# A change to a kernel

A Trainium2 kernel in raw Bass. Each change is traced through the code before it is run; then its result is given, and at the end why.

## The inputs

From the reference program:

~~~python
kernel_name = 'mk_gnn_ffn_d2_gnn_r16_ba2c1b'
~~~

The reference program's inputs, by name, type and shape:

~~~text
x: float32 [3125, 512]
src: int32 [50000]
dst: int32 [50000]
L0_gnn_Ws: float32 [8, 512, 64]
L0_gnn_Wb: float32 [8, 64]
L0_gnn_a_w: float32 [8, 128]
L0_gnn_a_b: float32 [8]
L0_ffn_Wr: float32 [512, 8]
L0_ffn_W1: float32 [8, 512, 128]
L0_ffn_b1: float32 [8, 128]
L0_ffn_W2: float32 [8, 128, 512]
L0_ffn_b2: float32 [8, 512]
L1_gnn_W_l: float32 [512, 512]
L1_gnn_W_r: float32 [512, 512]
L1_gnn_b: float32 [512]
L1_ffn_gate_w: float32 [64, 512]
L1_ffn_w1: float32 [64, 512, 256]
L1_ffn_w3: float32 [64, 512, 256]
L1_ffn_w2: float32 [64, 256, 512]
L1_ffn_sw1: float32 [512, 512]
L1_ffn_sw3: float32 [512, 512]
L1_ffn_sw2: float32 [512, 512]
~~~

## The kernel

This version passes the check below. Parts that the changes do not touch are left out, as marked.

~~~python
from contextlib import ExitStack
import numpy as np
import concourse.bass as bass
from concourse import mybir
ALU = mybir.AluOpType
ACT = mybir.ActivationFunctionType
AX = mybir.AxisListType
F32 = mybir.dt.float32
BF16 = mybir.dt.bfloat16
I32 = mybir.dt.int32
U32 = mybir.dt.uint32
ds = bass.ds
P = 128
# ... lines 14 to 16 left out
NT = -(-N // P)
# ... lines 18 to 34 left out
E0, F0, CAP0 = 8, 128, 256
# ... lines 36 to 40 left out
def pairs(eng, count, body):
    for u in range(2):
        body(u, 0, u)
    with eng.Fori(1, count // 2) as k:
        for u in range(2):
            body(k * 2 + u, k, u)
    if count % 2:
        body(count - 1, count // 2, 0)
def skewed(eng, count, skew, body, unroll=2, total=None):
# ... lines 50 to 52 left out
    turns = count // unroll if total is None else total
# ... lines 54 to 56 left out
    if total is None:
        for n in range(turns * unroll, count + skew):
# ... lines 59 to 64 left out
def within(n, count):
    return not isinstance(n, int) or 0 <= n < count
# ... lines 67 to 86 left out
    def sb(self, name, shape, dt=F32):
        return self.ctx.enter_context(self.nc.sbuf_tensor(f"{self.name}_{name}", shape, dt))
# ... lines 89 to 131 left out
        ch, vv = Chain(v, self.stat, n * 2), self.nc.vector
# ... lines 133 to 137 left out
        ch, vv = Chain(v, self.inv, n), self.nc.vector
# ... lines 139 to 146 left out
def build(nc, a, out, stop):
# ... lines 148 to 150 left out
    esrc = dram("esrc", [NSUP, SUP * P], I32)
    edst = dram("edst", [NSUP + 2, SUP * P], I32)
    xmid = dram("xmid", [NP, D])
    tab1 = dram("tab1", [NP, D + E0])
    sid = dram("sid", [E0, CAP0], I32)
# ... lines 156 to 159 left out
    with ExitStack() as top:
        sb = lambda name, shape, dt=F32: top.enter_context(nc.sbuf_tensor(name, shape, dt))
        K = Shared()
        K.ident = sb("ident", [P, P])
        K.iota = sb("iota", [P, P])
        K.ones = sb("ones", [P, P])
        K.part = sb("part", [P, 1])
        K.src = sb("src_of_item", [P, NIT * SUP], I32)
        K.rel = sb("rel_of_item", [P, NIT * SUP])
        K.blk = sb("blk_of_item", [1, NIT], I32)
        K.junk = sb("junk", [P, D])
        K.xsup = sb("xsup", [1, NX], I32)
        K.rdeg = sb("rdeg", [P, NT, 1])
        K.score = sb("score", [P, NT, 2 * H0])
# ... lines 174 to 187 left out
        K.mv = sb("ln_mv3", [P, NT, 2])
# ... lines 189 to 193 left out
        K.slot = sb("slot_of_item", [P, NI1], I32)
        K.ovf = sb("ovf", [1, P], I32)
        K.nov = sb("nov", [1, 1], I32)
        K.pair = sb("pair_slot", [P, NT, TOP], I32)
        K.gate = sb("pair_gate", [P, NT, TOP])
# ... lines 199 to 204 left out
def phase_first(nc, K, a, tabs, esrc, edst, w, wb, xnT):
    with Phase(nc, "fi") as p:
# ... lines 207 to 215 left out
        pad = p.sb("pad", [1, 3, SUP * P], I32)
        rowi = p.sb("rowi", [ER, 2, EC * P], I32)
        rowf = p.sb("rowf", [ER, 2, EC * P])
        xst = p.sb("xst", [NX, 2])
        xsti = p.sb("xsti", [NX, 4], I32)
        xi = p.sb("xi", [NX, 2, SUP * P], I32)
# ... lines 222 to 225 left out
        b0i = p.sb("b0i", [1, 2, NSUP], I32)
# ... lines 227 to 260 left out
        def _(g):
# ... lines 262 to 281 left out
            pairs(g, NT, save)
# ... lines 283 to 301 left out
        def _(c):
# ... lines 303 to 305 left out
            c.dma_start(flat(esrc)[E:ESLOT].unsqueeze(0), pad[:, 0, 0:ESLOT - E]).then_inc(edge, 16)
            c.dma_start(flat(edst)[0:SUP * P].unsqueeze(0), pad[:, 2, :]).then_inc(edge, 16)
            c.dma_start(flat(edst)[SUP * P + E:SUP * P + ESLOT].unsqueeze(0),
                        pad[:, 1, 0:ESLOT - E]).then_inc(edge, 16)
            c.dma_start(flat(edst)[SUP * P + ESLOT:].unsqueeze(0), pad[:, 2, :]).then_inc(edge, 16)
# ... lines 311 to 313 left out
            with nc.allow_non_contiguous_dma(reason="one word per super tile"):
# ... lines 315 to 335 left out
        def _(t):
# ... lines 337 to 344 left out
            tens.matmul(psY, K.ones[0:1, :], b0f[:, 0], start=True, stop=True)
            tens.matmul(psL, K.ones[0:1, 0:NX], b0f[:, 1], start=True, stop=True).then_inc(tdone, 1)
# ... lines 347 to 372 left out
        def _(v):
            vv = nc.vector
            nc.vector.memset(K.ones[:], 1.0).then_inc(consts, 1)
# ... lines 376 to 379 left out
            for kt in range(KT + 1):
                src = w[:, kt, 0:D] if kt < KT else wb[:]
                dst = w[:, kt, D:D + 2 * H0] if kt < KT else ctmp[:]
                wc(vv.tensor_tensor(prod[:, kt % 2], src.rearrange("p (h d) -> p h d", h=H0).unsqueeze(1)
                                    .to_broadcast([P, 2, H0, HD]), halves, ALU.mult))
                wc(vv.tensor_reduce(dst, prod[:, kt % 2].rearrange("p t h d -> p (t h) d"), AX.X, ALU.add))
# ... lines 386 to 395 left out
            vv.tensor_scalar(b0f[:, 0], b0f[:, 0], float(P), None, ALU.mult).then_inc(conv, 1)
# ... lines 397 to 409 left out
            vv.tensor_tensor(K.rel[:, 0:NET].rearrange("p (s h) -> p s h", h=SUP),
                             dstT[:].rearrange("p (s h) -> p s h", h=SUP),
                             psY.unsqueeze(2).to_broadcast([P, NSUP, SUP]), ALU.subtract)
# ... lines 413 to 430 left out
            ch(vv.tensor_scalar(xbad[:], xf[:, 1, 0:1], xlow[:], float(FAR), ALU.is_ge, ALU.mult))
# ... lines 432 to 437 left out
def phase_scores(nc, K, tab0, tabs, edst, w, wb, xnT, ex):
    LW = EC * P
    with Phase(nc, "sc") as p:
# ... lines 441 to 448 left out
        di = p.sb("di", [ER, 3, LW], I32)
# ... lines 450 to 487 left out
        def _(s):
# ... lines 489 to 494 left out
            pairs(s, NT, store)
# ... lines 496 to 505 left out
        def _(t):
# ... lines 507 to 537 left out
            pairs(t, NT, project)
# ... lines 539 to 562 left out
        def _(c_):
# ... lines 564 to 569 left out
            pairs(c_, NIT, copy)
# ... lines 571 to 574 left out
            pairs(c_, NT, fetch)
# ... lines 576 to 580 left out
        def _(v):
# ... lines 582 to 590 left out
            for d in range(2):
                vv.tensor_tensor_scan(rev(cum[:, d, :], d), rev(pen[:, d, :], d), rev(pen[:, d, :], d), 0.0,
                                      ALU.add, ALU.min)
                ins = vv.tensor_reduce(cin[:, d, 0:1], pen[:, d], AX.X, ALU.min)
# ... lines 595 to 597 left out
            vv.tensor_copy(pent[:], cin[:, :, 0:1].to_broadcast([ER, 2, H0])).then_inc(penr, 1)
# ... lines 599 to 622 left out
            pairs(v, NT, keep)
# ... lines 624 to 664 left out
def phase_aggregate(nc, K, name, table, ex, acc, a=None, own=None):
    with Phase(nc, name) as p:
# ... lines 667 to 809 left out
        def _(v):
# ... lines 811 to 813 left out
            def prep(n, k, q):
# ... lines 815 to 817 left out
                if ex is not None:
                    v.wait_ge(got[q], k * 32 + 32)
                    for h in range(SUP):
                        rows = G[:, q, h, 0:HV * HD].rearrange("p (h d) -> p h d", h=HV)
                        w = ex[:, ds(n * SUP + h, 1), 0:HV].rearrange("p o h -> p (o h)").unsqueeze(2)
                        ins = vv.tensor_tensor(rows, rows, w.to_broadcast([P, HV, HD]), ALU.mult)
# ... lines 824 to 867 left out
def phase_attend(nc, K, a, acc, xmid, tab1, lg):
    with Phase(nc, "at") as p:
# ... lines 870 to 901 left out
                    s.dma_start(xmid[ds(m * P, P), :], x1[:, qm, :]).then_inc(sx[qm], 16)
            skewed(s, NT, 3, step, XB)
            for q in range(XB):
                s.wait_ge(sx[q], 16 * ((NT + XB - 1 - q) // XB))
        @b.scalar
        def _(c):
            def step(n, k, q):
                u = q % 2
                if within(n, NT):
                    ln.scalar(c, n, u)
                m, km, qm = back(n, k, q, 1, XB)
                um = qm % 2
                if within(m, NT):
                    c.wait_ge(ln.ready, m + 1)
                    wait(c, turned, m - XB + 1)
                    wait(c, sn[qm], km * 16)
                    nc.scalar.activation(xn[:, qm, :], x1[:, qm, :], ACT.Identity, bias=ln.offset(um),
                                         scale=ln.scale(um)).then_inc(normed, 1)
                m = n - 2
                if within(m, NT):
                    c.wait_ge(normed, m + 1)
                    c.dma_start(tab1[ds(m * P, P), 0:D], xn[:, (q - 2) % XB, :]).then_inc(sn[(q - 2) % XB], 16)
                    c.wait_ge(turned, m + 1)
                    wait(c, prod, m - 1)
                    nc.scalar.activation(xnT[:, u, :], psT[u][:], ACT.Copy).then_inc(copied, 1)
            skewed(c, NT, 2, step, XB)
            for q in range(XB):
                c.wait_ge(sn[q], 16 * ((NT + XB - 1 - q) // XB))
        @b.tensor
        def _(t):
            t.wait_ge(wl, 16)
            def step(n, k, q):
                u = q % 2
                if within(n, NT):
                    t.wait_ge(normed, n + 1)
                    wait(t, copied, n - 1)
                    for kt in range(KT):
                        ins = nc.tensor.transpose(psT[u][:, kt * P:(kt + 1) * P], xn[:, q, kt * P:(kt + 1) * P], K.ident[:])
                    ins.then_inc(turned, 1)
                m, um = n - 1, 1 - u
                if within(m, NT):
                    t.wait_ge(copied, m + 1)
                    wait(t, read, m - 1)
                    for kt in range(KT):
                        ins = nc.tensor.matmul(psL[um][:, 0:E0], xnT[:, um, kt * P:(kt + 1) * P], wr[:, kt, :],
                                               start=(kt == 0), stop=(kt == KT - 1))
                    ins.then_inc(prod, 1)
            skewed(t, NT, 1, step, XB)
        @b.vector
        def _(v):
            vv = nc.vector
            d = Chain(v, dch)
            d(vv.tensor_scalar(den[:], acc[:, :, D:D + H0], 1e-30, None, ALU.max))
            d(vv.reciprocal(den[:], den[:]))
            d(vv.tensor_scalar(K.rdeg[:], acc[:, :, D + H0:D + EXW], 1.0, None, ALU.max))
            d(vv.reciprocal(K.rdeg[:], K.rdeg[:]))
            def step(n, k, q):
                u = q % 2
                if within(n, NT):
                    o = x1[:, q, :]
                    wait(v, sx[q], k * 16)
                    wait(v, normed, n - XB + 1)
                    vv.tensor_tensor(o.rearrange("p (h d) -> p h d", h=H0),
                                     acc[:, ds(n, 1), 0:D].rearrange("p o (h d) -> p (o h) d", h=H0),
                                     den[:, ds(n, 1), :].rearrange("p o h -> p (o h)").unsqueeze(2)
                                     .to_broadcast([P, H0, HD]), ALU.mult).then_inc(mean, 1)
                    v.wait_ge(xl[q], k * 16 + 16)
                    v.wait_ge(mean, n + 1)
                    vv.tensor_tensor(o, o, xt[:, q, :], ALU.add).then_inc(summed, 1)
                    v.wait_ge(summed, n + 1)
                    ln.stats(v, n, u, o)
                m = n - 1
                if within(m, NT):
                    ln.finish(v, m, 1 - u, normed)
                m, um = n - 4, u
                if within(m, NT):
                    v.wait_ge(prod, m + 1)
                    vv.tensor_scalar(lg[:, ds(m, 1), :].rearrange("p o e -> p (o e)"), psL[um][:, 0:E0], 0.0, None,
                                     ALU.add).then_inc(read, 1)
            skewed(v, NT, 4, step, XB)
# ... lines 982 to 987 stand in the diff
        pv = p.sb("pv", [P, 1])
        v_ = p.sb("v", [P, NT, E0])
        m8 = p.sb("m8", [P, E0])
        m1 = p.sb("m1", [E0, 1])
# ... lines 992 to 1000 stand in the diff
        tot = p.sb("tot", [P, NT, E0])
        inc = p.sb("inc", [P, NT, E0])
        rank = p.sb("rank", [P, NT, E0])
        zero = p.sb("zero", [P, NT])
        tri = p.sb("tri", [P, P])
        ri = p.sb("ri", [P, 3, NT, E0], I32)
        rf = p.sb("rf", [P, 2, NT, E0])
        tio = p.sb("tio", [P, NT])
        oa = p.sb("oa", [P, W, S], BF16)
        ob = p.sb("ob", [P, W, 2, S], BF16)
        obm = p.sb("obm", [P, W, S], BF16)
        idf = p.sb("idf", [S, E0, S])
        idi = p.sb("idi", [S, E0, S], I32)
        ps = [p.ps(f"ps{u}", [P, D]) for u in range(4)]
        psC = [p.ps(f"psC{u}", [P, D]) for u in range(2)]
        g1 = p.sem("g1"); vch = p.sem("vch"); tv = p.sem("tv"); vt = p.sem("vt"); ex = p.sem("ex"); xe = p.sem("xe")
        lc = p.sem("lc"); cs = p.sem("cs"); cd = p.sem("cd"); dd = p.sem("dd"); st = p.sem("st")
        b = p.block(K.counted)
        @b.gpsimd
        def _(g):
            nc.gpsimd.affine_select(out=tri[:], in_=K.ones[:], compare_op=ALU.is_gt, fill=0.0, base=0,
                                    pattern=[[1, P]], channel_multiplier=-1).then_inc(g1, 1)
            nc.gpsimd.iota(tio[:], [[1, NT]], base=0, channel_multiplier=0,
                           allow_small_or_imprecise_dtypes=True).then_inc(g1, 1)
        @b.sync
        def _(s):
            s.wait_ge(dd, 1)
            s.dma_start(tab1[:, D:D + E0].rearrange("(t p) e -> p t e", p=P), v_[:]).then_inc(st, 16)
            s.wait_ge(dd, 2)
            s.dma_start(sid.rearrange("e (a b) -> a e b", b=S), idi[:]).then_inc(st, 16)
            s.wait_ge(st, 32)
        @b.scalar
        def _(c):
            c.wait_ge(ex, 1)
            nc.scalar.activation(v_[:], v_[:], ACT.Exp).then_inc(xe, 1)
        flat = lambda t: t[:].rearrange("p t e -> p (t e)")
        @b.tensor
        def _(t):
            tens = nc.tensor
            t.wait_ge(tv, 1)
            tens.transpose(ps[0][0:E0, 0:P], m8[:], K.ident[:]).then_inc(vt, 1)
            t.wait_ge(tv, 2)
            tens.matmul(ps[1][:, 0:E0], K.ones[0:E0, :], dg[:], start=True, stop=True).then_inc(vt, 1)
            t.wait_ge(tv, 3)
# ... lines 1045 to 1052 stand in the diff
            tens.matmul(ps[1][:, 0:W], tri[:], flat(hit), start=True, stop=True)
            tens.matmul(ps[2][:, 0:W], K.ones[:], flat(hit), start=True, stop=True).then_inc(vt, 1)
            t.wait_ge(tv, 5)
            tens.matmul(ps[1][:, 0:W], tri[:], flat(hit), start=True, stop=True)
            tens.matmul(ps[2][:, 0:W], K.ones[:], flat(hit), start=True, stop=True).then_inc(vt, 1)
            t.wait_ge(tv, 6)
            for e in range(E0):
                for k in range(NT):
                    ins = tens.matmul(ps[3][0:S, e * 2 * S:(e + 1) * 2 * S], oa[:, k * E0 + e, :],
                                      ob[:, k * E0 + e, :, :].rearrange("p a b -> p (a b)"),
                                      start=(k == 0), stop=(k == NT - 1))
            ins.then_inc(vt, 1)
        @b.vector
        def _(v):
            vv = nc.vector
            ch = Chain(v, vch)
            eh = lambda t: t[:].rearrange("p t e -> p e t")
            bc = lambda t: t.unsqueeze(1).to_broadcast([P, NT, E0])
            v.wait_ge(g1, 2)
            ch(vv.tensor_reduce(pv[:], K.ident[:, 0:TAIL], AX.X, ALU.add))
            ch(vv.memset(zero[:], 0.0))
            lastl = lg[:, NT - 1, :]
            ch(vv.tensor_scalar(lastl, lastl, pv[:], None, ALU.mult))
            ch(vv.tensor_scalar(rank[:, 0, 0:1], pv[:], BIG, -BIG, ALU.mult, ALU.add))
            ch(vv.tensor_scalar(lastl, lastl, rank[:, 0, 0:1], None, ALU.add))
            vv.tensor_reduce(m8[:], eh(lg), AX.X, ALU.max).then_inc(tv, 1)
            v.wait_ge(vt, 1)
            ch(vv.tensor_reduce(m1[:], ps[0][0:E0, 0:P], AX.X, ALU.max))
            vv.tensor_scalar(dg[:], K.ident[0:E0, 0:E0], m1[:], None, ALU.mult).then_inc(tv, 1)
            v.wait_ge(vt, 2)
            vv.tensor_tensor(v_[:], lg[:], bc(ps[1][:, 0:E0]), ALU.subtract).then_inc(ex, 1)
            v.wait_ge(xe, 1)
            vv.tensor_reduce(rs[:], eh(v_), AX.X, ALU.add).then_inc(tv, 1)
            v.wait_ge(vt, 3)
            ch(vv.reciprocal(need[:], ps[2][:, 0:E0]))
            vv.tensor_tensor(v_[:], v_[:], bc(need[:]), ALU.mult).then_inc(dd, 1)
            v.wait_ge(st, 16)
# ... lines 1090 to 1106 stand in the diff
            vv.tensor_reduce(m8[:], eh(gt), AX.X, ALU.add).then_inc(tv, 1)
            def ranks():
                ch(vv.tensor_copy(flat(tot), ps[2][:, 0:W]))
                for e in range(E0):
                    ins = vv.tensor_tensor_scan(inc[:, :, e], tot[:, :, e], zero[:], 0.0, ALU.add, ALU.add)
                ch(ins)
                ch(vv.tensor_tensor(inc[:], inc[:], tot[:], ALU.subtract))
                ch(vv.tensor_tensor(flat(rank), flat(inc), ps[1][:, 0:W], ALU.add))
            v.wait_ge(vt, 4)
            ch(vv.tensor_scalar(need[:], ps[0][:, 0:E0], -1.0, float(CAP0), ALU.mult, ALU.add))
            ranks()
            ch(vv.tensor_tensor(rank[:], rank[:], bc(need[:]), ALU.is_lt))
            ch(vv.tensor_tensor(hit[:], hit[:], rank[:], ALU.mult))
            vv.tensor_tensor(hit[:], hit[:], gt[:], ALU.add).then_inc(tv, 1)
            v.wait_ge(vt, 5)
            ranks()
            ch(vv.tensor_copy(ri[:, 0], rank[:]))
            ch(vv.tensor_single_scalar(ri[:, 1], ri[:, 0], 4, ALU.arith_shift_right))
            ch(vv.tensor_single_scalar(ri[:, 2], ri[:, 0], S - 1, ALU.bitwise_and))
            ch(vv.tensor_copy(rf[:], ri[:, 1:3]))
            ch(vv.tensor_scalar(gt[:], hit[:], -1000.0, 1000.0, ALU.mult, ALU.add))
            ch(vv.tensor_tensor(rf[:, 0], rf[:, 0], gt[:], ALU.add))
            io = K.iota[:, 0:S].unsqueeze(1).to_broadcast([P, W, S])
            for j, o in ((0, oa), (1, obm)):
                ch(vv.tensor_tensor(o[:], io, rf[:, j].rearrange("p t e -> p (t e)").unsqueeze(2).to_broadcast([P, W, S]),
                                    ALU.is_equal))
            ch(vv.tensor_scalar(ob[:, :, 0, :], obm[:], K.part[:], None, ALU.mult))
            vv.tensor_tensor(ob[:, :, 1, :].rearrange("p (t e) s -> p t e s", e=E0),
                             obm[:].rearrange("p (t e) s -> p t e s", e=E0),
                             tio[:].unsqueeze(2).unsqueeze(3).to_broadcast([P, NT, E0, S]), ALU.mult).then_inc(tv, 1)
            v.wait_ge(vt, 6)
            r = ps[3][0:S, 0:E0 * 2 * S].rearrange("a (e w b) -> a e w b", w=2, b=S)
            ch(vv.tensor_scalar(idf[:], r[:, :, 1, :], float(P), None, ALU.mult))
            ch(vv.tensor_tensor(idf[:], idf[:], r[:, :, 0, :], ALU.add))
            vv.tensor_copy(idi[:], idf[:]).then_inc(dd, 1)
def phase_experts0(nc, K, a, tab1, sid, xmid):
    HC = CAP0 // P
    NJ = E0 * HC
    R = D + E0
    with Phase(nc, "e0") as p:
        ix = p.sb("ix", [P, NJ], I32)
        g = p.sb("g", [P, NJ, R])
        w1 = p.sb("w1", [P, E0, KT, F0])
        w2 = p.sb("w2", [F0, E0, D])
        b1 = p.sb("b1", [F0, E0])
        b2 = p.sb("b2", [P, E0, D])
        xT = p.sb("xT", [P, 2, KT, CAP0])
        hT = p.sb("hT", [F0, 2, CAP0])
        y = p.sb("y", [P, 2, HC, D])
        psT = [p.ps(f"psT{u}", [P, D]) for u in range(4)]
        psH = [p.ps(f"psH{u}", [P, D]) for u in range(2)]
        psY = [p.ps(f"psY{u}", [P, D]) for u in range(2)]
        il = p.sem("il"); wl = [p.sem(f"wl{e}") for e in range(E0)]; cl = p.sem("cl"); got = [p.gather_sem(f"got{e}") for e in range(E0)]; turned = p.sem("turned"); cop = p.sem("cop")
        hd = p.sem("hd"); act = p.sem("act"); yd = p.sem("yd"); yb = p.sem("yb"); yr = p.sem("yr"); sca = p.gather_sem("sca")
        b = p.block(K.counted)
        @b.sync
        def _(s):
            with nc.allow_non_contiguous_dma(reason="slot tokens to one per partition"):
                s.dma_start(ix[:], sid.rearrange("e (c p) -> p (e c)", p=P)).then_inc(il, 16)
            s.dma_start(w1[:, 0], a["L0_ffn_W1"][0].rearrange("(kt p) f -> p kt f", p=P)).then_inc(wl[0], 16)
            s.dma_start(w2[:, 0], a["L0_ffn_W2"][0]).then_inc(wl[0], 16)
            with nc.allow_non_contiguous_dma(reason="biases to one per partition"):
                s.dma_start(b1[:], a["L0_ffn_b1"].rearrange("e f -> f e")).then_inc(cl, 16)
            s.dma_start(b2[:].rearrange("p e d -> p (e d)"),
                        a["L0_ffn_b2"].rearrange("e d -> (e d)").partition_broadcast(P)).then_inc(cl, 16)
            for e in range(1, E0):
                s.dma_start(w1[:, e], a["L0_ffn_W1"][e].rearrange("(kt p) f -> p kt f", p=P)).then_inc(wl[e], 16)
                s.dma_start(w2[:, e], a["L0_ffn_W2"][e]).then_inc(wl[e], 16)
        @b.gpsimd
        def _(q):
            q.wait_ge(il, 16)
            for j in range(NJ):
                q.indirect_dma_start(g[:, j, :], None, tab1,
                                     bass.IndirectOffsetOnAxis(ix[:, j:j + 1], 0)).then_inc(got[j // HC], 16)
            for e in range(E0):
                q.wait_ge(yr, HC * (e + 1))
                if e:
                    q.wait_ge(sca, 16 * HC * e)
                for c in range(HC):
                    j = e * HC + c
# ... lines 1187 to 1190 left out
        def _(t):
            tens = nc.tensor
            for e in range(E0):
# ... lines 1194 to 1204 left out
                for kt in range(KT):
                    ins = tens.matmul(psH[u][:, 0:CAP0], w1[:, e, kt, :], xT[:, u, kt, :],
# ... lines 1207 to 1214 left out
        def _(c_):
            for e in range(E0):
# ... lines 1217 to 1226 left out
                nc.scalar.activation(hT[:, u, :], psH[u][:, 0:CAP0], ACT.Gelu, bias=b1[:, e:e + 1]).then_inc(act, 1)
# ... lines 1228 to 1539 left out
def phase_route1(nc, K, sc):
# ... lines 1541 to 1543 left out
    with Phase(nc, "r1") as p:
# ... lines 1545 to 1556 left out
        ni = p.sb("ni", [P, 2, E1], I32)
# ... lines 1558 to 1563 left out
        qi = p.sb("qi", [P, 3, NT, TOP], I32)
# ... lines 1565 to 1583 left out
        def _(g):
            nc.gpsimd.affine_select(out=tri[:], in_=K.ones[:], compare_op=ALU.is_gt, fill=0.0, base=0,
# ... lines 1586 to 1589 left out
        def _(t):
            tens = nc.tensor
            t.wait_ge(g1, 2)
            for c in range(CH):
# ... lines 1594 to 1596 left out
                tens.matmul(ps[1][:, 0:TC * E1], K.ones[:], cols, start=True, stop=True).then_inc(vt, 1)
# ... lines 1598 to 1615 left out
        def _(v):
# ... lines 1617 to 1629 left out
            ch(vv.tensor_tensor(ok[:], top[:, :, 0:TOP], den[:].to_broadcast([P, NT, TOP]), ALU.mult))
            ch(vv.tensor_reduce(pv[:], K.ident[:, 0:TAIL], AX.X, ALU.add))
            ch(vv.tensor_scalar(pv[:], pv[:], -1000.0, 1000.0, ALU.mult, ALU.add))
            ch(vv.tensor_scalar(exf[:, NT - 1, :], exf[:, NT - 1, :], pv[:], None, ALU.add))
            io = K.iota[:, 0:E1].unsqueeze(1).to_broadcast([P, NT, E1])
            for k in range(TOP):
                ins = vv.tensor_tensor(oh[:, k], io, exf[:, :, k:k + 1].to_broadcast([P, NT, E1]), ALU.is_equal)
# ... lines 1637 to 1649 left out
            ch(vv.tensor_scalar(n_e[:], inc[:, :, NT - 1], float(CAP1), None, ALU.min))
# ... lines 1651 to 1658 left out
            ch(vv.tensor_scalar(ovx[0:1, 0:1], ovi[0:1, E1 - 1:E1], float(E1 - 1), None, ALU.add))
# ... lines 1660 to 1663 left out
            ch(vv.tensor_reduce(oq[:], zero[:], AX.X, ALU.add))
            vv.tensor_scalar(oq[:], oq[:], float(E1 - 1), None, ALU.min).then_inc(tv, 1)
            v.wait_ge(vt, CH + 1)
            ch(vv.tensor_copy(K.ovf[:], ps[2][0:1, 0:P]))
            for k in range(TOP):
                ch(vv.tensor_tensor(both[:], oh[:, k], within[:], ALU.mult))
                ch(vv.tensor_reduce(pos[:, :, k], both[:], AX.X, ALU.add))
                ch(vv.tensor_tensor(both[:], oh[:, k], ovx[:].unsqueeze(1).to_broadcast([P, NT, E1]), ALU.mult))
                ch(vv.tensor_reduce(ovb[:, :, k], both[:], AX.X, ALU.add))
            ch(vv.tensor_copy(qi[:, 0], pos[:]))
            ch(vv.tensor_single_scalar(qi[:, 1], qi[:, 0], 7, ALU.arith_shift_right))
            ch(vv.tensor_single_scalar(qi[:, 2], qi[:, 0], P - 1, ALU.bitwise_and))
            ch(vv.tensor_copy(qf[:], qi[:, 1:3]))
            ch(vv.tensor_scalar(far[:], qf[:, 0], 0.5, None, ALU.is_gt))
            ch(vv.tensor_tensor(tmp[:], qf[:, 0], ovb[:], ALU.add))
            ch(vv.tensor_scalar(tmp[:], tmp[:], float(E1 - 1), None, ALU.add))
# ... lines 1680 to 1682 left out
            ch(vv.tensor_scalar(valid[:], pos[:], float(CAP1), None, ALU.is_lt))
            ch(vv.tensor_scalar(tmp[:], item[:], float(P), None, ALU.mult))
            ch(vv.tensor_tensor(tmp[:], tmp[:], qf[:, 1], ALU.add))
            ch(vv.tensor_tensor(tmp[:], tmp[:], valid[:], ALU.mult))
            ch(vv.tensor_scalar(tmp[:], tmp[:], float(NI1 * P - 1), None, ALU.min))
# ... lines 1688 to 1701 left out
            pairs(v, NT * TOP, pairo)
            v.wait_ge(om, NT * TOP)
            ch(vv.tensor_scalar(idf[:], psI[0:NI1, P:2 * P], float(P), None, ALU.mult))
# ... lines 1705 to 1707 left out
def phase_experts1(nc, K, a, tab3, ys):
    NW = 4
    FT = F1 // P
    with Phase(nc, "e1") as p:
# ... lines 1712 to 1730 left out
        up = p.sem("up")
# ... lines 1732 to 1761 left out
        def load(s, n, k, q, e):
            wait(s, up, n - NW + 1)
# ... lines 1764 to 1793 left out
        def _(t):
            tens = nc.tensor
            def step(n, k, q):
                u = q % 2
                m, km, qm = prev(n, k, q, 1)
                if n_ok(n, q, 1):
# ... lines 1800 to 1806 left out
                    ins.then_inc(up, 1)
# ... lines 1808 to 1830 left out
        def _(c):
            def step(n, k, q):
                m, km, qm = prev(n, k, q, 1)
                um = qm % 2
                if n_ok(n, q, 1):
                    c.wait_ge(up, m + 1)
# ... lines 1837 to 1844 left out
                if n_ok(n, q, 0):
                    u = q % 2
                    c.wait_ge(turned, n + 1)
                    wait(c, up, n - 1)
# ... lines 1849 to 1936 left out
~~~

## The check

Each version is built for the chip and then run in the instruction-level simulator with its race detector on. The run must end, and the outputs must be finite and agree with the reference within bounds. A version can fail by a data race, a semaphore race, a deadlock, NaN or inf, wrong values, a read of memory that it has not written, or a refusal by the build. The simulator fills memory that was never written with NaN and refuses most reads of bytes that still belong to an earlier tile. The race detector takes semaphore waits and drains, with what follows from them, as order. Queue order serves between TensorE's matmuls and transposes, except in the row-tile case below; on another engine it does not order a compute instruction's write after an earlier compute instruction's read, whatever the distance. It also counts as data races, when nothing orders them, two engines on one PSUM bank and 32-partition quadrant, reads included; two matmuls from different row tiles of one tiling mode into one bank and quadrant; and two Pool instructions in which different Q7 cores both read or both write the same 16 partitions, the cores being counted from each operand's start partition. A wait on an engine's compute instruction covers its earlier compute instructions. Most reads of SBUF or PSUM bytes last written under another tensor's name are refused, padding included.

## Change 1, to the kernel above

~~~diff
--- before.py
+++ after.py
@@ -982,6 +982,8 @@
             v.wait_ge(read, NT)
 def phase_route0(nc, K, lg, tab1, sid):
     BITS = 30
+    STEPS = BITS // 2
+    NC = 3
     W = NT * E0
     S = 16
     with Phase(nc, "r0") as p:
@@ -992,9 +994,13 @@
         dg = p.sb("dg", [E0, E0])
         rs = p.sb("rs", [P, E0])
         thr = p.sb("thr", [P, E0], I32)
-        cand = p.sb("cand", [P, E0], I32)
-        bit = p.sb("bit", [P, 1], I32)
-        msk = p.sb("msk", [P, E0], I32)
+        cand = p.sb("cand", [P, NC, E0], I32)
+        inc_ = p.sb("inc_", [P, NC, E0], I32)
+        bit = p.sb("bit", [P, 1])
+        msk = p.sb("msk", [P, E0, NC])
+        up = p.sb("up", [P, E0], I32)
+        hits = p.sb("hits", [P, NC, NT, E0])
+        cnt = p.sb("cnt", [P, NC, E0])
         hit = p.sb("hit", [P, NT, E0])
         gt = p.sb("gt", [P, NT, E0])
         need = p.sb("need", [P, E0])
@@ -1045,8 +1051,9 @@
             tens.matmul(ps[2][:, 0:E0], K.ones[:], rs[:], start=True, stop=True).then_inc(vt, 1)
             def count(n, k, u):
                 t.wait_ge(cs, n + 1)
-                tens.matmul(psC[u][:, 0:E0], K.ones[:], m8[:], start=True, stop=True).then_inc(cd, 1)
-            pairs(t, BITS, count)
+                tens.matmul(psC[u][:, 0:NC * E0], K.ones[:], cnt[:].rearrange("p c e -> p (c e)"), start=True,
+                            stop=True).then_inc(cd, 1)
+            pairs(t, STEPS, count)
             t.wait_ge(tv, 4)
             t.wait_ge(g1, 2)
             tens.matmul(ps[0][:, 0:E0], K.ones[:], m8[:], start=True, stop=True)
@@ -1090,17 +1097,24 @@
             ch(vv.tensor_scalar(v_[:, NT - 1, :], v_[:, NT - 1, :], pv[:], None, ALU.add))
             ch(vv.tensor_scalar(v_[:, NT - 1, :], v_[:, NT - 1, :], 1.0, None, ALU.subtract))
             ch(vv.memset(thr[:], 0))
-            ch(vv.memset(bit[:], 1 << (BITS - 1)))
+            ch(vv.memset(bit[:], float(1 << (BITS - 2))))
+            for c in range(NC):
+                ins = vv.memset(inc_[:, c, :], (c + 1) << (BITS - 2))
+            ch(ins)
             def step(n, k, u):
                 c = Chain(v, lc, n * 5)
-                c(vv.tensor_tensor(cand[:], thr[:], bit[:].to_broadcast([P, E0]), ALU.bitwise_or))
-                c(vv.tensor_tensor(hit[:], v_[:], bc(cand[:].bitcast(F32)), ALU.is_ge))
-                vv.tensor_reduce(m8[:], eh(hit), AX.X, ALU.add).then_inc(cs, 1)
+                c(vv.tensor_tensor(cand[:], thr[:].unsqueeze(1).to_broadcast([P, NC, E0]), inc_[:], ALU.bitwise_or))
+                c(vv.tensor_tensor(hits[:], v_[:].unsqueeze(1).to_broadcast([P, NC, NT, E0]),
+                                   cand[:].bitcast(F32).unsqueeze(2).to_broadcast([P, NC, NT, E0]), ALU.is_ge))
+                vv.tensor_reduce(cnt[:], hits[:].rearrange("p c t e -> p c e t"), AX.X, ALU.add).then_inc(cs, 1)
+                vv.tensor_single_scalar(inc_[:], inc_[:], 2, ALU.logical_shift_right)
                 v.wait_ge(cd, n + 1)
-                c(vv.tensor_scalar(msk[:], psC[u][:, 0:E0], CAP0 - 0.5, -1.0, ALU.is_gt, ALU.mult))
-                c(vv.scalar_tensor_tensor(thr[:], msk[:], bit[:], thr[:], ALU.bitwise_and, ALU.bitwise_or))
-                c(vv.tensor_single_scalar(bit[:], bit[:], 1, ALU.logical_shift_right))
-            pairs(v, BITS, step)
+                c(vv.tensor_scalar(msk[:], psC[u][:, 0:NC * E0].rearrange("p (c e) -> p e c", c=NC), CAP0 - 0.5, bit[:],
+                                   ALU.is_gt, ALU.mult))
+                vv.tensor_scalar(bit[:], bit[:], 0.25, None, ALU.mult)
+                c(vv.tensor_reduce(up[:], msk[:], AX.X, ALU.add))
+                c(vv.tensor_tensor(thr[:], thr[:], up[:], ALU.bitwise_or))
+            pairs(v, STEPS, step)
             tf = bc(thr[:].bitcast(F32))
             ch(vv.tensor_tensor(gt[:], v_[:], tf, ALU.is_gt))
             ch(vv.tensor_tensor(hit[:], v_[:], tf, ALU.is_equal))
~~~

### Trace

1. The hunks, in order.
- Constants: `STEPS = BITS // 2` is 15, and `NC = 3`.
- Buffers: `cand` becomes [P,3,E0] I32. New are `inc_` [P,3,E0] I32, `up` [P,E0] I32, `hits` [P,3,NT,E0] F32 and `cnt` [P,3,E0] F32. `bit` turns F32, and `msk` turns F32 [P,E0,3].
- TensorE: `count` multiplies `cnt` into `psC[u][:, 0:24]`, 15 times instead of 30; semaphores `cs` and `cd`.
- VectorE start: `bit` is set to 2^28, and `inc_` by three memsets.
- VectorE loop: `step` is rewritten with two unchained updates; semaphores `lc`, `cs`, `cd`.

2. Trip count. `pairs(…, 15, …)` runs n=0 (u=0) and n=1 (u=1), then `Fori(1, 7)`, k=1..6, giving n=2..13. Then `if count % 2` gives `body(14, 7, 0)`. The parity of 14 is 0, so u keeps alternating. Both engines use the same sequence. `cs` ends at 15, and the last TensorE wait is `cs >= 15`; `cd` likewise. Closed.

3. Does `Chain(v, lc, n * 5)` still match? The old step chained cand, hit, msk, thr and bit: five. The new one chains cand, hits, msk, up and thr: five. Step 0 covers 1..5, step 1 starts at base 5, step 14 at base 70, in agreement with the increments. The class body is left out, but its use in the old step requires this count. The reduce into `cnt` and the two in-place updates do not touch `lc`. The additional `ch(ins)` for `inc_` is counted by the running chain on `vch`, as are the other `ch` calls.

4. Initial writes. `thr` and `bit` are memset and chained. The `inc_` memsets write disjoint rows c=0,1,2, and `ch(ins)` waits on the last, which covers the earlier two. The values are 1, 2 and 3 times 2^28; the largest, 805306368, fits in int32 and is exact in fp32.

5. Is the unchained `inc_` shift a race? `c(...cand...)` has read `inc_` and its completion is awaited before the shift issues, so the write after read is ordered. The next reader is cand of step n+1. Between them stand `v.wait_ge(cd, n + 1)` and `c(...msk...)`; the chained wait on msk is on a later VectorE instruction and covers the shift. The Trainium skill's VectorE page warns that the per-op DRAIN does not make a same-engine read-after-write safe; here a semaphore does it.

6. Is the unchained `bit` update a race? msk reads `bit[:]` as a pointer scalar and is chained, so `bit * 0.25` writes after it has completed. The following reduce reads only `msk`. Its chained wait covers the `bit` write long before msk of step n+1 reads it. Closed by `c(vv.tensor_reduce(up[:], …))`.

7. The count path. The reduce into `cnt` increments `cs`; the matmul waits `cs >= n+1`. The next write of `cnt`, in step n+1, follows `v.wait_ge(cd, n + 1)`, so the matmul has read it. `hits` is rewritten in step n+1 after the msk wait, which covers the reduce that read it. `psC[0]` at n=2 is written after `cs >= 3`; that increment follows msk of step 0 having completed. No bank overlap between engines exists: during matmul n+1 VectorE is past the read of `psC[u]` from step n.

8. Operand shapes. The `hits` comparison has three free dimensions: v_ with steps (0, E0, 1), cand with (E0, 0, 1). The existing multiply into `ob` also has three, including zero steps, on the same instruction. The reduce reads "p c e t", with steps (NT*E0, 1, E0), and writes [P,3,E0]; AX.X takes t, the intended axis. msk has one PSUM input, which the PSUM page allows, with one immediate and an fp32 [P,1] pointer scalar. "p (c e) -> p e c" has sizes 24 to (8,3), matching `msk`. The matmul writes 24 columns; `ps[3][0:S, e * 2 * S…]` already uses 256 columns of an equal [P,D] tile, so 24 fit.

9. Are the bitwise operands uniform? cand and thr both combine I32 with I32, and the skill states raw-bit OR and logical shifts are exact. `msk` is no longer used bitwise; its value is 0 or `bit`, in fp32. `up` receives 0, 1, 2 or 3 times a power of four, exact in fp32, so the conversion to I32 loses nothing.

10. Is the arithmetic the same search? At step 0 the candidates are thr | k·2^28, k=1..3. Larger candidates admit fewer values, so the passing ones form a prefix, and their number times `bit` is the two-bit digit. Suppose counts 900, 300, 40: the first two exceed 255.5, msk is (2^28, 2^28, 0), up is 2·2^28, and thr gains the upper bit only, as two single-bit steps would give. At n=7 `bit` is 2^14 and `inc_` is (1,2,3)·2^14. At n=14 `bit` is 1 and `inc_` is (1,2,3). All 30 bits are settled, and thr's low bits are clear before each OR. No candidate exceeds 0x3fffffff, a finite float below 2, so no NaN pattern is compared.

11. Does anything miss the removed writes? `hit` was loop scratch; its first use afterwards is the write `ch(vv.tensor_tensor(hit[:], v_[:], tf, ALU.is_equal))`. `m8` was also loop scratch; later it is written by `vv.tensor_reduce(m8[:], eh(gt)…)` before `tv` reaches 4. The earlier PE read of `m8` ended at `vt >= 1`. All `msk` and `cnt` bytes are written before reading, each under its own name. "inc_" does not collide with "inc".

12. Builder checks. `vv.tensor_reduce(up[:], msk[:], AX.X, ALU.add)` accumulates fp32 into an I32 output. Could a low-precision check refuse it? The output is four bytes wide and the sums are exact, but the check's dtype list is not printed and the Trainium skill does not say. The printed lines show no refusal. `hits` adds 96·NT bytes per partition against 1024·NT for oa, ob and obm together; the total cannot be formed, but the growth is small beside them.

13. Weighing. Ordering, counts and the radix-four arithmetic all close. The riskiest access is the in-place `inc_` shift without its own increment, closed by the chained wait on msk before the next cand. The remaining doubt is the fp32-to-I32 add reduction at build. The forecast is that the version passes.

Verdict before the run: it passes the check (chance of passing: 76 in 100).

### Result

The version was refused by the build.

~~~text
ValueError: Not accumulating in float32! This might be a precision bug. Fix or silence `with nc.allow_low_precision(reason=...):`
  line 1072, in phase_route0: @b.vector
  line 1117, in _: pairs(v, STEPS, step)
  line 43, in pairs: body(u, 0, u)
  line 1115, in step: c(vv.tensor_reduce(up[:], msk[:], AX.X, ALU.add))
~~~

## Trying a fix

Step 12 raised this doubt: the refusal at line 1115 is for the sum of F32 `msk` into I32 `up`. A repair can sum in F32, here into the idle `m8`, and convert separately; the added chained instruction makes the per-step count six.

~~~diff
--- before.py
+++ after.py
@@ -1103,5 +1103,5 @@
             ch(ins)
             def step(n, k, u):
-                c = Chain(v, lc, n * 5)
+                c = Chain(v, lc, n * 6)
                 c(vv.tensor_tensor(cand[:], thr[:].unsqueeze(1).to_broadcast([P, NC, E0]), inc_[:], ALU.bitwise_or))
                 c(vv.tensor_tensor(hits[:], v_[:].unsqueeze(1).to_broadcast([P, NC, NT, E0]),
@@ -1113,5 +1113,6 @@
                                    ALU.is_gt, ALU.mult))
                 vv.tensor_scalar(bit[:], bit[:], 0.25, None, ALU.mult)
-                c(vv.tensor_reduce(up[:], msk[:], AX.X, ALU.add))
+                c(vv.tensor_reduce(m8[:], msk[:], AX.X, ALU.add))
+                c(vv.tensor_copy(up[:], m8[:]))
                 c(vv.tensor_tensor(thr[:], thr[:], up[:], ALU.bitwise_or))
             pairs(v, STEPS, step)
~~~

The reduction now ends in F32, and `tensor_copy` turns exact multiples of a power of four into I32 before the OR. `m8` is free between the transpose, closed by `vt >= 1`, and the reduction of `gt`. Each step chains six instructions, so `lc` ends at 90, and no space is added. The remaining risk is a later build check or a race that the refusal hid, such as on the four-dimensional `hits` operands. Chance of passing: 88 in 100.

The patched version passed the check.

The run confirms that the F32 sum into `m8`, its copy to I32 and `n * 6` build and pass together; the patched version was not run on a chip. The patch cures the fault: the reduction now adds in F32, without an override. It gives up nothing of the radix-four search but adds one chained instruction and its wait to each of the 15 steps. No printed line shows another place to mend.

## Why change 1 failed

The deciding rule is that the builder wants an add reduction to end in float32, unless the code overrides the check. It comes from the builder's own message, and it goes by the output's dtype and not by the values. The old loop had no integer sum: its one add reduction went to F32 `m8`, and it took `msk` into `thr` with a bitwise AND and OR.

On a chip. The build refuses this version, so no program exists and nothing reaches a chip.

The trace in hindsight. Step 12 reached the deciding line, quoted it, and asked whether a low-precision check could refuse it. It answered with "The printed lines show no refusal", resting on the absence of a stated rule, and step 13 kept the doubt but forecast a pass, which was false. The other add reductions printed in `phase_route0` go to tiles declared through `sb` with F32 as its default, such as `rs`, `m8`, `pv` and `cnt`, so `up` was the only integer one there. That difference deserved more weight than the forecast of 76 gave it.

Step 12 offered exactness and four-byte width as grounds for acceptance, and step 9 is right that the conversion to I32 loses nothing. Both speak of values and do not show that the builder accepts the reduction. The same exactness is what lets the patched version convert in a separate `tensor_copy`. The arithmetic of the search in step 10 holds.

To carry over. When a change adds an add reduction on VectorE, check the dtype of its output tile: the builder wants float32 there, and refuses another dtype, such as I32 here, unless the check is overridden, even where the sum is exact. Sum into an F32 tile, convert with a separate copy, and recount the chained instructions.
